# A change to a kernel

A Trainium2 kernel in raw Bass. Each change is traced through the code before it is run; then its result is given, and at the end why.

## The inputs

From the reference program:

~~~python
kernel_name = 'mk_seq_preln_d1_jaxref_r4_e4cb5b'
~~~

The reference program's inputs, by name, type and shape:

~~~text
L0_attn_x: float32 [8, 1024, 256]
L0_attn_ln1_g: float32 [256]
L0_attn_ln1_b: float32 [256]
L0_attn_ln2_g: float32 [256]
L0_attn_ln2_b: float32 [256]
L0_attn_Wr: float32 [256, 256]
L0_attn_Ww: float32 [256, 256]
L0_attn_Wk: float32 [256, 256]
L0_attn_Wv: float32 [256, 256]
L0_attn_Wo: float32 [256, 256]
L0_attn_time_decay: float32 [256]
L0_attn_time_first: float32 [256]
L0_attn_Wkey: float32 [1024, 256]
L0_attn_Wval: float32 [256, 1024]
L0_attn_Wrec: float32 [256, 256]
L0_ffn_expert_sel: float32 [32, 256]
L0_ffn_keys: float32 [32, 256, 128]
L0_ffn_values: float32 [32, 128, 256]
~~~

## The kernel

This version passes the check below. Parts that the changes do not touch are left out, as marked.

~~~python
from contextlib import ExitStack
import numpy as np
import concourse.bass as bass
from concourse import mybir
F32 = mybir.dt.float32
F32R = mybir.dt.float32r
BF16 = mybir.dt.bfloat16
U32 = mybir.dt.uint32
I32 = mybir.dt.int32
ALU = mybir.AluOpType
ACT = mybir.ActivationFunctionType
AX_X = mybir.AxisListType.X
P = 128
LN_EPS = 1e-5
WKV_EPS = 1e-8
B, S, D, F = 8, 1024, 256, 1024
E, DE, TOPK = 32, 128, 4
N = B * S
TILE = 512
NT = N // TILE
J = TILE // P
KD = D // P
KF = F // P
assert S == 2 * TILE and D == 256
ROW = D + TOPK
BLOCK = 256
SUB = BLOCK // P
MAIN = N - TILE
LIST = MAIN + BLOCK
OVERFLOW = E * LIST
EMPTY = OVERFLOW + TOPK * TILE
LIST_ROWS = EMPTY + BLOCK
assert (TOPK + 1) * (MAIN - TILE + 1) > MAIN * TOPK
RING = 8
UNIT = P
EARLY = ((N - TILE) * TOPK - E * (UNIT - 1)) // UNIT // (SUB * RING) * RING
UNITS = -(-((N * TOPK - E) // UNIT + E) // (SUB * RING)) * SUB * RING
# ... lines 38 to 43 stand in the diff
LOADS = 8
ROUND_FIRST = 6
FILLS = 4
FILL_SP = 16
FILL_RINGS = (E - FILL_SP) // FILLS
HEAD = SUB * RING
assert FILL_SP == FILLS * FILL_RINGS and HEAD <= EARLY * SUB
LIST_ENDS, PLANNED = 1, 2
LATE_Y = RING // 2 * SUB * D
EXPERT_WORDS = RING * SUB * D + RING // 2 * SUB * (2 * KD * DE + ROW + 2 * KD * P + 2 * P) + SUB * TOPK + RING * SUB
RESID_PIECES = 4
RESID_PIECE = N // P // RESID_PIECES
RESID_AHEAD = 2
PART = E // LOADS
SPACED = 2 * OUT_ROWS
C_IDENT, C_TRI, C_EXPERT, C_LIST, C_OUTROW, C_BLOCK = 0, 128, 256, 288, 320, 336
C_END = C_BLOCK + UNITS
def after(eng, sem, count):
    if isinstance(count, int) and count <= 0:
        return
    eng.wait_ge(sem, count)
def program(nc, x, w_time, w_out, w_rec, w_key, w_val, ln_params, decay_in, sel_in, expert_in,
            consts_in, out, lists, expert_rows, residual):
    with ExitStack() as whole:
        def sem(name):
            return whole.enter_context(nc.semaphore(name))
        def keep(name, shape, dt=F32):
            return whole.enter_context(nc.sbuf_tensor(name, shape, dt))
        consts = keep("consts", [P, C_END])
        gates = keep("gates", [P, N // P, TOPK])
        list_end = keep("list_end", [P, E])
        count = keep("count", [P, E])
        full = keep("full", [P, E])
        zeros = keep("zeros", [P, ROW])
# ... lines 78 to 92 left out
        plan_row = keep("plan_row", [P, UNITS], I32)
        plan_mark = keep("plan_mark", [P, UNITS])
        fill_row = keep("fill_row", [P, E], I32)
        plan_ready, plan_read = sem("plan_ready"), sem("plan_read")
        rows_odd = keep("rows_odd", [P, J, ROW])
        slot = keep("slot", [P, 2, J * TOPK], U32)
        experts_at = nc.sbuf_base
        plan_scratch_at, experts_end = experts_at + LATE_Y * 4, experts_at + EXPERT_WORDS * 4
        experts_split, filled, last_scattered, area_cleared = (
            sem(n) for n in ("experts_split", "filled", "last_scattered", "area_cleared"))
        scattered = [sem(f"scattered_{h}") for h in ("even", "odd")]
# ... lines 104 to 109 left out
        with ExitStack() as combine:
            summing = combine_phase(nc, combine, sem, locals())
            with nc.Block() as block:
                @block.sync
                def _(sp):
# ... lines 115 to 118 left out
                def _(pe):
# ... lines 120 to 123 left out
                def _(act):
# ... lines 125 to 128 left out
                def _(dve):
# ... lines 130 to 133 left out
                def _(pool):
# ... lines 135 to 140 left out
def mix_phase(nc, mix, sem, g):
    x, out = g["x"], g["out"]
    consts, gates, list_end, zeros = g["consts"], g["gates"], g["list_end"], g["zeros"]
    count, full = g["count"], g["full"]
    ones_bf, tri_bf, ident = g["ones_bf"], g["tri_bf"], g["ident"]
    residual, lists = g["residual"], g["lists"]
    values_hi, experts_lo, experts_raw = g["values_hi"], g["experts_lo"], g["experts_raw"]
    plan_ready, resid, resid_loaded = g["plan_ready"], g["resid"], g["resid_loaded"]
    plan_read = g["plan_read"]
    plan_expert, plan_row, plan_mark, fill_row = (g[n] for n in ("plan_expert", "plan_row", "plan_mark",
                                                                 "fill_row"))
    slot, scattered, last_scattered, filled, area_cleared, experts_split = (
        g[n] for n in ("slot", "scattered", "last_scattered", "filled", "area_cleared", "experts_split"))
# ... lines 154 to 205 left out
    xp = sb("xp", [P, 2, J, D])
# ... lines 207 to 227 left out
    chosen = sb("chosen", [P, J * TOPK, E])
    mask = sb("mask", [P, J, E], BF16)
    place = sb("place", [P, J, E])
    slot_f = sb("slot_f", [P, J * TOPK])
    out_row = sb("out_row", [P, J, TOPK])
    expert = sb("expert", [P, J, TOPK])
# ... lines 234 to 266 left out
    x1_stored = per("x1_stored_even x1_stored_odd")
# ... lines 268 to 277 left out
        y_ready, xp_ready, xn2_ready, xn2t_ready, klo_ready, cm_ready, x1_ready, x3_ready = per(
            "xn1_ready xn1t_ready ku_ready ev_ready den_ready num_ready carry_ready rden_ready "
            "thn_ready "
            "y_ready xp_ready xn2_ready xn2t_ready klo_ready cm_ready x1_ready x3_ready")
# ... lines 282 to 297 left out
    def landed(eng, sems, p, pair, back, each=1):
        after(eng, sems[(p - back) % 2], 16 * each * (pair + (p - back) // 2 + 1))
    STEPS = NT + 3
    OUTPUTS_AT, RANKS_AT, ROUTE_AT, ROUTE_LATE, YLOW_AT = 4, 5, 3, 4, 6
    def stages(t):
        if not isinstance(t, int):
            return True, True, True, True, True
        return t < NT, 1 <= t <= NT, 2 <= t <= NT + 1, t + 1 < NT, 3 <= t <= NT + 2
    def run(eng, step):
        for t in range(4):
            step(t, t % 2, t // 2)
        with eng.Fori(2, NT // 2 - 1) as pair:
            step(2 * pair, 0, pair)
            step(2 * pair + 1, 1, pair)
        for t in range(NT - 2, STEPS):
# ... lines 313 to 315 left out
    def on_sync(sp):
        sp.dma_start(x_sb[:, 0], x[0:TILE, :].rearrange("(j p) d -> p j d", p=P)).then_inc(x_loaded[0], 16)
        for name, to, source in (("decay", decay[:], "decay_in"), ("ln", ln[:], "ln_params"),
                                 ("t", raw_t[:], "w_time"), ("consts", consts[:], "consts_in"),
                                 ("o", raw_o[:], "w_out"), ("k", raw_k[:], "w_key"),
                                 ("r", raw_r[:], "w_rec"), ("v", raw_v[:], "w_val"),
                                 ("sel", sel[:], "sel_in")):
# ... lines 323 to 327 left out
        for row in range(OVERFLOW, LIST_ROWS, UNIT):
            sp.dma_start(lists[row:row + UNIT, :], zeros[:]).then_inc(area_cleared, 16)
        def step(t, p, pair):
            has_t, has_u, has_v, has_next, _ = stages(t)
            if has_next and not (isinstance(t, int) and t == 0):
                after(sp, xx_ready, t)
                sp.dma_start(x_sb[:, 1 - p], x[bass.ds((t + 1) * TILE, TILE), :]
                             .rearrange("(j p) d -> p j d", p=P)).then_inc(x_loaded[1 - p], 16)
            if has_v:
                after(sp, x1_ready, t - 1)
                sp.dma_start(residual[bass.ds((t - 2) * TILE, TILE), :]
                             .rearrange("(j p) d -> p j d", p=P), xp[:, p]).then_inc(x1_stored[p], 16)
            if isinstance(t, int) and t == NT:
                sp.wait_ge(o_ready, NT)
                sp.wait_ge(xp_ready, NT)
                sp.wait_ge(t2_ready, 2 * NT)
                for n in range(LOADS):
                    sp.dma_start(experts_raw[:, part(n), :], g["expert_in"][:, part(n), :]
                                 ).then_inc(experts_loaded[n], 16)
        run(sp, step)
        for stored in x1_stored:
            sp.wait_ge(stored, 16 * NT // 2)
        sp.wait_ge(val_ready, NT)
        for n in range(RESID_AHEAD):
            load_resid(sp, resid, residual, resid_loaded[0], n)
    def on_tensor(pe):
# ... lines 354 to 366 left out
        def t1(tile, q):
            after(pe, xn1_ready, tile + 1)
            after(pe, xn2t_ready, 2 * tile - 2)
            for k in range(KD):
                transposes(TR, xn1[:, q], k, t1_ready)
        def step(t, p, pair):
            has_t, has_u, has_v, has_next, _ = stages(t)
            U, V = t - 1, t - 2
            opening, closing = (isinstance(t, int) and t == n for n in (NT - 1, NT))
# ... lines 376 to 383 left out
            def branch_transposes():
                if has_v:
# ... lines 386 to 388 left out
                    for j in range(J):
                        for m in range(KD):
                            at = (j % 2) * D + m * P
                            mm = pe.transpose(ps[:, MISC + j // 2, at:at + P], th_c[:, m, j * P:(j + 1) * P], ident)
# ... lines 393 to 410 left out
            if has_t:
                for m in range(8):
                    if isinstance(t, int) and t == 1 and m < 2:
                        continue
                    if m == 0:
                        after(pe, xn1t_ready, 2 * t + 2)
                        after(pe, kr_ready, KF * (t - 1) - 1)
                        after(pe, rank_used, t - 2)
                    elif m == 1:
                        after(pe, kr_ready, KF * (t - 1))
# ... lines 421 to 445 left out
            def key(m):
# ... lines 447 to 450 left out
                if m < 2:
                    if has_t:
                        pe.wait_ge(ku_ready, 2 * t + m + 1)
                    elif m == 0:
                        after(pe, kr_ready, KF * U - 1)
                        pe.wait_ge(rank_used, V)
                    else:
                        after(pe, kr_ready, KF * U)
# ... lines 459 to 466 left out
            if has_v:
                after(pe, x3_ready, V + 1)
# ... lines 469 to 474 left out
            if has_u:
# ... lines 476 to 478 left out
                after(pe, x1_ready, U)
# ... lines 480 to 561 left out
    def plan_sums(pe):
        pe.wait_ge(plan_counts, 1)
        for n, lhs in enumerate((ones_bf[0:PARTS, :], spread[:, 0, :])):
# ... lines 565 to 568 left out
    def on_scalar(act):
# ... lines 570 to 579 left out
        def step(t, p, pair):
            has_t, has_u, has_v, has_next, _ = stages(t)
            U, V = t - 1, t - 2
            last = isinstance(t, int) and V == NT - 1
            opening = isinstance(t, int) and t == NT - 1
# ... lines 585 to 633 left out
            def square(m):
                if has_u:
                    act.wait_ge(kr_ready, KF * U + m + 1)
                    after(act, klo_ready, KF * U + m + 1 - KRING)
                    act.activation(ksq[:, m % KRING, :], kr[:, m % KRING, :], ACT.Square).then_inc(ksq_ready, 1)
                    act.activation(k_hi[:, m, :], kr[:, m % KRING, :], ACT.Square).then_inc(khi_ready, 1)
            def exponentials():
                if has_v:
                    act.wait_ge(logits_ready, V + 1)
                    after(act, mask_ready, V)
# ... lines 644 to 664 left out
            if has_v:
                landed(act, scattered, p, pair, 4, J * TOPK)
# ... lines 667 to 675 left out
            if has_next and not (isinstance(t, int) and t == 0):
                after(act, xp_ready, t)
                ln_apply(0, xn1[:, 1 - p], x_sb[:, 1 - p], t + 1, xn1_ready)
            if has_t:
                exponentials()
            square(3)
            if not has_t:
                exponentials()
            relu(7)
            if has_u:
                for m in range(KD):
                    act.wait_ge(rec_ready, KD * U + m + 1)
                    if isinstance(t, int) and U == 0 and m == 0:
                        act.wait_ge(setup_v, 5)
                    ins = act.activation(th_c[:, m, :], ps[:, MISC + m, :], ACT.Tanh, scale=0.5,
                                         bias=rec_bias[:, m:m + 1])
                ins.then_inc(thc_ready, 1)
            if opening:
                y_high()
            if has_next:
                hi1(t + 1)
            square(4)
            square(5)
            if not opening:
                y_high()
            square(6)
            square(7)
            if isinstance(t, int) and t == 0:
                for n, (hi, raw) in enumerate(((wk_hi, raw_k), (wr_hi, raw_r), (wv_hi, raw_v))):
                    act.wait_ge(folded, n + 1)
                    act.activation(hi[:], raw[:], ACT.Copy).then_inc(split_hi, 1)
        def round_experts(first, end):
            act.wait_ge(val_ready, NT)
            for n in range(first, end):
                act.wait_ge(experts_loaded[n], 16)
                act.activation(values_hi[:, part(n), :], experts_raw[:, part(n), KD * DE:],
                               ACT.Copy).then_inc(experts_rounded, 1)
        run(act, step)
    over_step = sem("over_step")
    place_summed = sem("place_summed")
    plan = []
    def on_vector(dve):
        def settled(s, n):
            settled_on(dve, s, n)
        def ln_stats(n, src, tile):
            after(dve, rs_ready[n], tile)
            for j in range(J):
                ins = dve.bn_stats(stats[:, n, j, :], src[:, j, :])
            ins.then_inc(stats_ready[n], 1)
        def ln_aggr(n, tile):
            settled(stats_ready[n], tile + 1)
            for j in range(J):
                ins = dve.bn_aggr(mv[:, n, j, :], stats[:, n, j, :])
            ins.then_inc(mv_ready[n], 1)
        def lo1(tile):
            for k in range(KD):
                dve.wait_ge(hi1_ready, 2 * tile + k + 1)
                dve.tensor_tensor(xn1t_lo[:, k, :], ps[:, TR + k, :], xn1t_hi[:, k, :].bitcast(F32),
                                  ALU.subtract).then_inc(xn1t_ready, 1)
        def split(hi, lo, raw, n):
            dve.wait_ge(split_hi, n + 1)
            dve.tensor_tensor(lo[:], raw[:], hi[:].bitcast(F32),
                              ALU.subtract).then_inc(split_lo, 1)
        def split_experts(first, end):
            for n in range(first, end):
                dve.wait_ge(experts_rounded, n + 1)
                dve.tensor_tensor(experts_lo[:, part(n), KD * DE:], experts_raw[:, part(n), KD * DE:],
                                  values_hi[:, part(n), :].bitcast(F32),
                                  ALU.subtract).then_inc(experts_split, 1)
        SPLIT_FIRST = 6
        def split_last(dve):
            split_experts(SPLIT_FIRST, LOADS)
        def first_norm_stats(tile, q):
            ln_stats(0, x_sb[:, q], tile)
            ln_aggr(0, tile)
        def step(t, p, pair):
            has_t, has_u, has_v, has_next, _ = stages(t)
            U, V = t - 1, t - 2
            opening, closing = (isinstance(t, int) and t == n for n in (NT - 1, NT))
            if isinstance(t, int) and t == 0:
# ... lines 756 to 758 left out
                dve.memset(zeros[:], 0.0).then_inc(setup_v, 1)
# ... lines 760 to 778 left out
                dve.tensor_copy(out_row[:], consts[:, C_OUTROW:C_OUTROW + J * TOPK]
# ... lines 780 to 802 left out
            if has_u:
                dve.wait_ge(o_ready, U + 1)
                landed(dve, x1_stored, p, pair, 3)
                after(dve, x3_ready, U - 1)
# ... lines 807 to 838 left out
            if isinstance(t, int) and V == NT - 1:
                overflow_homes()
                plan_head()
                dve.wait_ge(rs_ready[2], NT)
# ... lines 843 to 917 left out
        def route(t, p, pair, V):
# ... lines 919 to 930 left out
            dve.tensor_copy(gates[:, bass.ds(V * J, J), :], top8[:, :, 0:TOPK])
            after_route(3)
            dve.tensor_copy(expert[:], top8_at[:, :, 0:TOPK]).then_inc(route_step, 1)
            after_route(4)
            landed(dve, scattered, p, pair, 4, J * TOPK)
# ... lines 936 to 938 left out
            dve.tensor_scalar(out_row[:], out_row[:], float(TILE * TOPK), None, ALU.add)
            after(dve, placed_ready, V)
            dve.tensor_tensor(
                chosen[:].rearrange("p (j k) e -> p j k e", j=J),
                consts[:, C_EXPERT:C_EXPERT + E].unsqueeze(1).unsqueeze(1).broadcast_to([P, J, TOPK, E]),
                expert[:].unsqueeze(3).broadcast_to([P, J, TOPK, E]),
# ... lines 945 to 949 left out
        def route_slots(t, p, pair, V):
# ... lines 951 to 957 left out
            if isinstance(t, int) and V == NT - 1:
                overflow()
            elif isinstance(V, int) and V >= NT - 3:
                dve.wait_ge(place_ready, V + 1)
                dve.tensor_tensor(chosen[:].rearrange("p (j k) e -> p j k e", j=J),
                                  chosen[:].rearrange("p (j k) e -> p j k e", j=J),
                                  place[:].unsqueeze(2).broadcast_to([P, J, TOPK, E]),
# ... lines 965 to 968 left out
            landed(dve, scattered, p, pair, 4, J * TOPK)
            dve.tensor_copy(slot[:, p, :], slot_f[:]).then_inc(slot_ready, 1)
            if isinstance(t, int) and V == NT - 1:
# ... lines 972 to 980 left out
        def overflow_homes():
            first = consts[:, C_LIST:C_LIST + E]
            dve.wait_ge(rank_used, NT - 1)
# ... lines 984 to 986 left out
            chained_over(dve.tensor_tensor_scan(full_before[:], zeros[:, 0:E], full[:], 0.0, ALU.add, ALU.add))
            chained_over(dve.tensor_tensor(full_before[:], full_before[:], full[:], ALU.subtract))
            chained_over(dve.tensor_scalar(shift[:], full_before[:], float(TILE), float(OVERFLOW - MAIN),
# ... lines 990 to 992 left out
            chained_over(dve.tensor_scalar(blocks_i[:], blocks_i[:], UNIT.bit_length() - 1, None,
# ... lines 994 to 997 left out
            dve.tensor_copy(full_late[:, 0:E], zeros[:, 0:E])
            chained_over(dve.tensor_copy(full_late[:, E:PARTS], full[:]))
        def overflow():
            dve.wait_ge(place_ready, NT)
# ... lines 1002 to 1007 left out
            dve.tensor_tensor(chosen[:].rearrange("p (j k) e -> p j k e", j=J),
                              chosen[:].rearrange("p (j k) e -> p j k e", j=J),
                              place[:].unsqueeze(2).broadcast_to([P, J, TOPK, E]),
                              ALU.mult).then_inc(placed_ready, 1)
        def list_ends():
            first = consts[:, C_LIST:C_LIST + E]
            dve.wait_ge(rank_used, NT)
            chained_over(dve.tensor_tensor(count[:], list_end[:], first, ALU.subtract))
            chained_over(dve.tensor_scalar(upto[:], count[:], float(MAIN), None, ALU.min))
            dve.tensor_tensor(fill_row[:], upto[:], first, ALU.add).then_inc(plan_ready, 1)
# ... lines 1018 to 1022 left out
        def plan_head():
            passing = chosen[:, 0:HEAD, :]
            at = [P, HEAD, E]
            unit = consts[:, C_BLOCK:C_BLOCK + HEAD]
            dve.wait_ge(slot_ready, NT - 1)
            chained(dve.tensor_tensor_scan(upto[:], zeros[:, 0:E], early[:], 0.0, ALU.add, ALU.add))
            chained(dve.tensor_tensor(passing, unit.unsqueeze(2).broadcast_to(at),
                                      upto[:].unsqueeze(1).broadcast_to(at), ALU.is_ge))
# ... lines 1031 to 1033 left out
            chained(dve.tensor_tensor(passing, passing, upto[:].unsqueeze(1).broadcast_to(at), ALU.mult))
# ... lines 1035 to 1037 left out
            chained(dve.scalar_tensor_tensor(plan_row[:, 0:HEAD], head_first[:], float(UNIT), slot_f[:],
                                             ALU.mult, ALU.add))
        def plan_begin(dve):
            dve.wait_ge(plan_ready, LIST_ENDS)
            chained(dve.tensor_scalar(blocks_i[:], count[:], float(UNIT - 1), None, ALU.add))
            chained(dve.tensor_scalar(blocks_i[:], blocks_i[:], UNIT.bit_length() - 1, None,
# ... lines 1044 to 1048 left out
            chained(dve.tensor_tensor_scan(units_upto[:], zeros[:, 0:PARTS], units[:], 0.0, ALU.add, ALU.add))
            for c, row in enumerate((units_upto, offset, full_late)):
                chained(dve.tensor_tensor(diag[:, c, :], row[0:PARTS, :], ident[0:PARTS, 0:PARTS], ALU.mult))
# ... lines 1052 to 1065 left out
        def plan_experts(dve):
# ... lines 1067 to 1070 left out
            chained(dve.scalar_tensor_tensor(pr[:], pb[:], float(UNIT), pt[:], ALU.mult, ALU.add))
        def plan_rows(dve):
            chained(dve.scalar_tensor_tensor(pt[:], pf[:], float(TILE), pt[:], ALU.mult, ALU.subtract))
            chained(dve.tensor_scalar(pt[:], pt[:], float(OVERFLOW - MAIN), None, ALU.add))
            chained(dve.scalar_tensor_tensor(pt[:], pb[:], float(MAIN // UNIT), pt[:], ALU.is_ge, ALU.mult))
# ... lines 1076 to 1078 left out
            dve.tensor_tensor(plan_row[:, HEAD:UNITS], pr[:], pt[:], ALU.add).then_inc(plan_ready, 1)
        run(dve, step)
        plan.extend((split_last, plan_begin, plan_counted, plan_experts, plan_rows))
    def on_gpsimd(pool):
# ... lines 1083 to 1094 left out
        def ln0_scale(tile, q):
# ... lines 1096 to 1110 left out
            after(pool, xp_ready, tile - 1)
# ... lines 1112 to 1119 left out
        def scatter(t, q, first, last):
            if not stages(t)[4]:
                return
            if first == 0:
                if isinstance(t, int) and t == NT + 2:
                    pool.wait_ge(area_cleared, 16 * (LIST_ROWS - OVERFLOW) // UNIT)
                settled_on(pool, slot_ready, t - 2)
            for n in range(first, last):
                pool.indirect_dma_start(
                    lists, bass.IndirectOffsetOnAxis(ap=slot[:, q, n:n + 1], axis=0),
                    rows[q][:, n // TOPK, :], None).then_inc(
                        last_scattered if isinstance(t, int) and t == NT + 2 else scattered[q], 16)
        def step(t, p, pair):
            has_t, has_u, has_v, has_next, _ = stages(t)
            U, V = t - 1, t - 2
            if isinstance(t, int) and t == 0:
                ln0_scale(t, 0)
            opening, closing, ending = (isinstance(t, int) and t == n for n in (NT - 1, NT, NT + 1))
            def places(tile):
                pool.wait_ge(place_ready, tile + 1)
                pool.tensor_tensor(chosen[:].rearrange("p (j k) e -> p j k e", j=J),
                                   chosen[:].rearrange("p (j k) e -> p j k e", j=J),
                                   place[:].unsqueeze(2).broadcast_to([P, J, TOPK, E]),
                                   ALU.mult).then_inc(placed_ready, 1)
            if has_u:
                ln_scale(1, U)
                if isinstance(t, int) and U == 0:
                    split(1, wr_hi, wr_lo, raw_r)
                    split(2, wv_hi, wv_lo, raw_v)
            ahead = 4 if ending else 2
            scatter(t, 1 - p, 0, ahead)
            if has_u:
                pool.wait_ge(xn2_ready, J * (U + 1))
                pool.tensor_tensor(xp[:, 1 - p], xp[:, 1 - p], x_sb[:, 1 - p], ALU.add).then_inc(xx_ready, 1)
            if has_v:
                if not isinstance(V, int) or V > 0:
                    settled_on(pool, x3_ready, V)
                ln_scale(2, V)
            scatter(t, 1 - p, ahead, 6)
            if has_next:
                ln0_scale(t + 1, 1 - p)
            scatter(t, 1 - p, 6, 8)
            if has_t:
                for m in range(KD):
                    pool.wait_ge(thn_ready, 2 * t + m + 1)
                    pool.wait_ge(rden_ready, 2 * t + m + 1)
                    pool.tensor_tensor(th_r[:, m, :], th_r[:, m, :], u[:, m, :],
                                       ALU.mult).then_inc(yprod_ready, 1)
            scatter(t, 1 - p, 8, 16)
            if isinstance(t, int) and t == 0:
                split(0, wk_hi, wk_lo, raw_k)
            if has_v and not opening and not (isinstance(V, int) and V >= NT - 3):
                places(V)
        run(pool, step)
    return on_sync, on_tensor, on_scalar, on_vector, on_gpsimd, plan_sums, plan
def expert_phase(nc, scope, sem, g):
    ident, plan_ready = g["ident"], g["plan_ready"]
    plan_expert, plan_row, plan_mark = g["plan_expert"], g["plan_row"], g["plan_mark"]
    lists, expert_rows = g["lists"], g["expert_rows"]
    scattered, last_scattered, filled, area_cleared, experts_split = (
        g[n] for n in ("scattered", "last_scattered", "filled", "area_cleared", "experts_split"))
    fill_row, zeros = g["fill_row"], g["zeros"]
# ... lines 1182 to 1184 left out
    def sems(name, n):
        return [sem(f"{name}_{i}") for i in range(n)]
    values_hi, experts_lo, experts_raw = g["values_hi"], g["experts_lo"], g["experts_raw"]
    plan_read, (plan_sums, plan) = g["plan_read"], g["mixing"][5:]
    SLOTS = RING // 2
# ... lines 1190 to 1192 left out
    keys = sb("keys", [P, SLOTS, SUB, 2, KD * DE], F32R)
    xr = sb("xr", [P, SLOTS, SUB, ROW])
    xt_hi, xt_lo = (sb(f"xt_{h}", [P, SLOTS, KD, BLOCK], F32R) for h in ("hi", "lo"))
    h_hi, h_lo = (sb(f"h_{h}", [P, SLOTS, BLOCK], F32R) for h in ("hi", "lo"))
    mark = sb("mark", [P, SUB, TOPK])
# ... lines 1198 to 1200 left out
    XT, H, Y = 0, SLOTS, SLOTS + HBANKS
    rows_loaded = sems("rows_loaded", SLOTS)
    sent, pe_step = g["sent"], g["pe_step"]
    (keyhi_ready, keylo_ready, xhi_ready, x_ready, hhi_ready, h_ready, ycopy_ready, mark_ready,
     dest_ready) = (sem(n) for n in ("keyhi_ready keylo_ready xhi_ready x_ready hhi_ready "
                                     "h_ready ycopy_ready mark_ready dest_ready").split())
    def loop(eng, step, drain=0):
        with eng.Fori(1, NSTEPS // RING) as ring:
            for r in range(RING):
                step(RING * ring + r, r, ring)
        for i in range(NSTEPS, NSTEPS + drain):
            step(i, i % RING, i // RING)
    def raw_keys(e):
        return experts_raw[:, bass.ds(e, 1), 0:KD * DE].rearrange("p a w -> p (a w)")
    def of_units(eng, table, step, top):
        _, values = nc.values_load_multi_w_load_instructions(
            table[0:1, bass.ds(step * SUB, SUB)], engines=(eng.engine,), min_val=0, max_val=top,
            skip_runtime_bounds_check_because="make_plan writes all of the table, bounded, ahead of plan_ready")
        return values
    def enters(i):
        return not isinstance(i, int) or i < NSTEPS
    def lagging(i, lag):
        return not isinstance(i, int) or lag <= i < NSTEPS + lag
    def settled_on(eng, s, n, also=None):
        if isinstance(n, int):
            eng.wait_ge(s, n)
            if also:
                eng.wait_ge(also, n)
        else:
            with eng.register() as value:
                eng.reg_mov(value, n)
                eng.wait_ge(plan_ready, 1)
                eng.wait_ge(s, value)
                if also:
                    eng.wait_ge(also, value)
    def fill(eng, first):
        _, at = nc.values_load_multi_w_load_instructions(
            fill_row[0:1, first:first + FILLS], engines=(eng.engine,), min_val=0, max_val=OVERFLOW - UNIT)
# ... lines 1239 to 1268 stand in the diff
    def on_tensor(pe):
        def step(i, r, ring):
            if lagging(i, Y_LAG):
                b, q = i - Y_LAG, (r - Y_LAG) % SLOTS
                experts = of_units(pe, plan_expert, b, E - 1)
                pe.wait_ge(h_ready, b + 1)
                after(pe, ycopy_ready, b - YBANKS + 1)
                for s, e in enumerate(experts):
                    v_hi = values_hi[:, bass.ds(e, 1), :].rearrange("p a w -> p (a w)")
                    v_lo = experts_lo[:, bass.ds(e, 1), KD * DE:].rearrange("p a w -> p (a w)")
                    cols = ps[:, Y + q % YBANKS, s * D:(s + 1) * D]
                    c = slice(s * P, (s + 1) * P)
                    pe.matmul(cols, h_hi[:, q, c], v_hi, start=True, stop=False)
                    pe.matmul(cols, h_hi[:, q, c], v_lo, start=False, stop=False)
                    mm = pe.matmul(cols, h_lo[:, q, c], v_hi, start=False, stop=True)
            if enters(i):
                pe.wait_ge(rows_loaded[r % SLOTS], 16 * SUB * (2 * ring + r // SLOTS + 1))
                for k in range(KD):
                    for s in range(SUB):
                        mm = pe.transpose(ps[:, XT + r % SLOTS, k * BLOCK + s * P:k * BLOCK + (s + 1) * P],
                                          xr[:, r % SLOTS, s, k * P:(k + 1) * P], ident)
            if lagging(i, H_LAG):
                b, q = i - H_LAG, (r - H_LAG) % SLOTS
                pe.wait_ge(keylo_ready, b + 1)
                pe.wait_ge(x_ready, b + 1)
                after(pe, h_ready, b - HBANKS + 1)
                for s in range(SUB):
                    c = slice(s * P, (s + 1) * P)
                    n = 0
                    for k in range(KD):
                        for half, m in ((0, xt_hi), (0, xt_lo), (1, xt_hi)):
                            mm = pe.matmul(ps[:, H + q % HBANKS, c],
                                           keys[:, q, s, half, k * DE:(k + 1) * DE],
                                           m[:, q, k, c], start=n == 0, stop=n == 3 * KD - 1)
                            n += 1
            mm.then_inc(pe_step, 1)
        pe.wait_ge(plan_ready, LIST_ENDS)
        for i in range(RING):
            if i == 2:
                plan_sums(pe)
            if i == Y_LAG:
                pe.wait_ge(plan_read, 1)
                pe.wait_ge(experts_split, LOADS)
            step(i, i, 0)
# ... lines 1313 to 1325 stand in the diff
                for s, e in enumerate(experts):
                    ins = act.activation(keys[:, q, s, 0, :], raw_keys(e), ACT.Copy)
                ins.then_inc(keyhi_ready, 1)
                act.wait_ge(pe_step, i + 1)
                act.activation(xt_hi[:, q].rearrange("p k b -> p (k b)"), ps[:, XT + q, :],
                               ACT.Copy).then_inc(xhi_ready, 1)
            if lagging(i, H_LAG):
                b, q = i - H_LAG, (r - H_LAG) % SLOTS
                act.wait_ge(pe_step, b + H_LAG + 1)
                act.activation(h_hi[:, q, :], ps[:, H + q % HBANKS, 0:BLOCK], ACT.Relu).then_inc(hhi_ready, 1)
            if lagging(i, Y_LAG):
                b, q = i - Y_LAG, (r - Y_LAG) % RING
                act.wait_ge(pe_step, b + Y_LAG + 1)
# ... lines 1339 to 1354 stand in the diff
        expert = {}
        def step(i, r, ring):
            if lagging(i, K_LAG):
                b, q = i - K_LAG, (r - K_LAG) % SLOTS
                if r == 0:
                    expert[b % RING if isinstance(b, int) else RING - 1] = of_units(dve, plan_expert, b, E - 1)
                dve.wait_ge(keyhi_ready, b + 1)
                for s, e in enumerate(expert[(r - K_LAG) % RING]):
                    ins = dve.tensor_tensor(keys[:, q, s, 1, :], raw_keys(e), keys[:, q, s, 0, :].bitcast(F32),
                                            ALU.subtract)
                ins.then_inc(keylo_ready, 1)
            if enters(i):
                q = r % SLOTS
                dve.wait_ge(rows_loaded[r % SLOTS], 16 * SUB * (2 * ring + r // SLOTS + 1))
                after(dve, dest_ready, i)
                dve.tensor_tensor(mark[:], xr[:, q, :, D:ROW],
                                  plan_mark[:, bass.ds(i * SUB, SUB)].unsqueeze(2).broadcast_to([P, SUB, TOPK]),
                                  ALU.subtract).then_inc(mark_ready, 1)
                dve.wait_ge(xhi_ready, i + 1)
                dve.tensor_tensor(xt_lo[:, q].rearrange("p k b -> p (k b)"), ps[:, XT + q, :],
                                  xt_hi[:, q].rearrange("p k b -> p (k b)").bitcast(F32),
                                  ALU.subtract).then_inc(x_ready, 1)
                if r < RING - 1:
                    expert[r] = of_units(dve, plan_expert, i, E - 1)
            if lagging(i, H_LAG):
                b, q = i - H_LAG, (r - H_LAG) % SLOTS
                dve.wait_ge(hhi_ready, b + 1)
                dve.scalar_tensor_tensor(h_lo[:, q, :], ps[:, H + q % HBANKS, 0:BLOCK], 0.0,
                                         h_hi[:, q, :].bitcast(F32), ALU.max, ALU.subtract
                                         ).then_inc(h_ready, 1)
            if enters(i):
                after(dve, sent[r], 16 * SUB * ring)
                dve.wait_ge(mark_ready, i + 1)
                dve.tensor_reduce(dest[:, r, :], mark[:], AX_X, ALU.min,
                                  apply_absolute_value=True).then_inc(dest_ready, 1)
# ... lines 1390 to 1396 left out
        dve.wait_ge(plan_ready, PLANNED)
        loop(dve, step, drain=H_LAG)
    def on_gpsimd(pool):
        def step(i, r, ring):
            settled_on(pool, ycopy_ready, i + 1, dest_ready)
            for s in range(SUB):
                pool.indirect_dma_start(
                    expert_rows, bass.IndirectOffsetOnAxis(ap=dest[:, r, s:s + 1], axis=0), y[:, r, s, :],
                    None, bounds_check=OUT_ROWS - 1, oob_is_err=False).then_inc(sent[r], 16)
# ... lines 1406 to 1408 left out
        pool.wait_ge(last_scattered, 16 * J * TOPK)
        for r in range(RING):
            pool.wait_ge(sent[r], 16 * SUB * NSTEPS // RING)
    return on_sync, on_tensor, on_scalar, on_vector, on_gpsimd
def combine_phase(nc, scope, sem, g):
# ... lines 1414 to 1418 left out
    ye = scope.enter_context(nc.sbuf_tensor("ye", [P, DEPTH, GROUPS, TOPK, D], F32))
    ye_loaded = [sem(f"ye_loaded_{r}") for r in range(DEPTH)]
    stored = sem("stored")
    sum_step, diag_ready, pair_ready = (sem(n) for n in ("sum_step", "diag_ready", "pair_ready"))
    ident = g["ident"]
    ALONE, PAIR = 2, TOPK - 2
# ... lines 1425 to 1430 left out
    def loop(eng, step):
        for i in range(DEPTH):
            step(i, i, 0)
        with eng.Fori(1, STEPS // DEPTH) as ring:
            for r in range(DEPTH):
                step(DEPTH * ring + r, r, ring)
    def on_sync(sp):
        def step(i, r, ring):
            tokens = GROUPS * P
            after(sp, sum_step, ADDS * (i - DEPTH + 1))
            sp.dma_start(ye[:, r], expert_rows[bass.ds(i * (tokens * TOPK), tokens * TOPK), :]
                         .rearrange("(g p k) d -> p g k d", p=P, k=TOPK)).then_inc(ye_loaded[r], 16)
        for r in range(RING):
            sp.wait_ge(sent[r], 16 * SUB * NSTEPS // RING)
        loop(sp, step)
    def on_vector(dve):
        def step(i, r, ring):
            if r == 0:
                first = isinstance(ring, int) and ring == 0
                dve.wait_ge(resid_loaded[not first], 16 * (RESID_AHEAD if first else RESID_PIECES - RESID_AHEAD))
            dve.wait_ge(ye_loaded[r], 16 * (ring + 1))
            for k in range(ALONE + 1):
                if k == ALONE:
                    dve.wait_ge(pair_ready, i + 1)
                for j in range(GROUPS):
                    if k > 0:
                        dve.wait_ge(sum_step, ADDS * i + (k - 1) * GROUPS + j + 1)
                    acc = resid[:, bass.ds(i * GROUPS + j, 1), :].rearrange("p a d -> p (a d)")
                    if k < ALONE:
                        dve.scalar_tensor_tensor(
                            acc, ye[:, r, j, k, :],
                            gates[:, bass.ds(i * GROUPS + j, 1), k:k + 1].rearrange("p a b -> p (a b)"),
                            acc, ALU.mult, ALU.add).then_inc(sum_step, 1)
                    else:
                        dve.tensor_tensor(acc, ps[:, r % BANKS, j * D:(j + 1) * D], acc,
                                          ALU.add).then_inc(sum_step, 1)
        loop(dve, step)
    def on_tensor(pe):
        def step(i, r, ring):
            pe.wait_ge(diag_ready, i + 1)
            pe.wait_ge(ye_loaded[r], 16 * (ring + 1))
            after(pe, sum_step, ADDS * (i - BANKS + 1))
            for j in range(GROUPS):
                for n in range(PAIR):
                    mm = pe.matmul(ps[:, r % BANKS, j * D:(j + 1) * D], diag[:, r % DIAGS, j, n, :],
                                   ye[:, r, j, ALONE + n, :], start=n == 0, stop=n == PAIR - 1)
            mm.then_inc(pair_ready, 1)
        loop(pe, step)
    def on_scalar(act):
        def diagonals(i, r):
            after(act, pair_ready, i - DIAGS + 1)
            for j in range(GROUPS):
                for n in range(PAIR):
                    ins = act.activation(
                        diag[:, r % DIAGS, j, n, :], ident, ACT.Copy,
                        scale=gates[:, bass.ds(i * GROUPS + j, 1), ALONE + n:ALONE + n + 1]
                        .rearrange("p a b -> p (a b)"))
            ins.then_inc(diag_ready, 1)
        def step(i, r, ring):
            diagonals(i, r)
            if isinstance(i, int) and i == 0:
                return
            store(i - 1, (r - 1) % DEPTH, ring if r else ring - 1)
        def store(i, r, ring):
            act.wait_ge(sum_step, ADDS * (i + 1))
            act.dma_start(out[bass.ds(i * (GROUPS * P), GROUPS * P), :].rearrange("(g p) d -> p g d", p=P),
                          resid[:, bass.ds(i * GROUPS, GROUPS), :]).then_inc(stored, 16)
# ... lines 1498 to 1500 left out
        act.wait_ge(stored, 16 * STEPS)
    return on_sync, on_tensor, on_scalar, on_vector
def kernel(**inputs):
# ... lines 1504 to 1508 left out
    consts = np.zeros((P, C_END), np.float32)
# ... lines 1510 to 1514 left out
    consts[:, C_OUTROW:C_OUTROW + J * TOPK] = ((np.arange(J)[None, :, None] * P + p[:, None, None]) * TOPK
                                              + np.arange(TOPK) + SPACED).reshape(P, -1)
# ... lines 1517 to 1533 left out
    for name, v in laid.items():
        arrays[f"in_{name}"] = np.ascontiguousarray(v)
        args[name] = nc.dram_tensor(f"in_{name}", v.shape, mybir.dt.from_np(v.dtype), kind="ExternalInput").ap()
    args["out"] = nc.dram_tensor("out_dram", (N, D), F32, kind="ExternalOutput").ap()
    args["lists"] = nc.dram_tensor("lists", (LIST_ROWS, ROW), F32, kind="Internal").ap()
    args["expert_rows"] = nc.dram_tensor("expert_rows", (N * TOPK, D), F32, kind="Internal").ap()
    args["residual"] = nc.dram_tensor("residual", (N, D), F32, kind="Internal").ap()
# ... lines 1541 to 1543 left out
~~~

## The check

Each version is built for the chip and then run in the instruction-level simulator with its race detector on. The run must end, and the outputs must be finite and agree with the reference within bounds. A version can fail by a data race, a semaphore race, a deadlock, NaN or inf, wrong values, a read of memory that it has not written, or a refusal by the build. The simulator fills memory that was never written with NaN and refuses most reads of bytes that still belong to an earlier tile. The race detector takes semaphore waits and drains, with what follows from them, as order. Queue order serves between TensorE's matmuls and transposes, except in the row-tile case below; on another engine it does not order a compute instruction's write after an earlier compute instruction's read, whatever the distance. It also counts as data races, when nothing orders them, two engines on one PSUM bank and 32-partition quadrant, reads included; two matmuls from different row tiles of one tiling mode into one bank and quadrant; and two Pool instructions in which different Q7 cores both read or both write the same 16 partitions, the cores being counted from each operand's start partition. A wait on an engine's compute instruction covers its earlier compute instructions. Most reads of SBUF or PSUM bytes last written under another tensor's name are refused, padding included.

## Change 1, to the kernel above

~~~diff
--- before.py
+++ after.py
@@ -38,6 +38,7 @@
 NSTEPS = UNITS // SUB
 K_LAG, H_LAG, Y_LAG = 1, 2, 4
 LAST_STEP = NSTEPS + Y_LAG
+ROWS_AHEAD = 2
 NBLOCKS = UNITS
 OUT_ROWS = N * TOPK
 W = KD * DE + D
@@ -1239,30 +1240,10 @@
         for row in at:
             eng.dma_start(lists[bass.ds(row, UNIT), :], zeros[:]).then_inc(filled, 16)
     def on_sync(sp):
-        def step(i, r, ring):
-            at = of_units(sp, plan_row, i, LIST_ROWS - UNIT)
-            after(sp, x_ready, i - SLOTS + 1)
-            for s, row in enumerate(at):
-                sp.dma_start(xr[:, r % SLOTS, s, :], lists[bass.ds(row, UNIT), :]
-                             ).then_inc(rows_loaded[r % SLOTS], 16)
         sp.wait_ge(plan_ready, LIST_ENDS)
-        sp.wait_ge(scattered[0], 16 * NT // 2 * J * TOPK)
-        sp.wait_ge(scattered[1], 16 * (NT // 2 - 1) * J * TOPK)
-        for i in range(FILL_RINGS * RING):
-            if i == RING:
-                sp.wait_ge(plan_ready, PLANNED)
-            step(i, i % RING, i // RING)
-            if i % RING == RING - 1:
-                fill(sp, i // RING * FILLS)
-        with sp.Fori(FILL_RINGS, EARLY // RING) as ring:
-            for r in range(RING):
-                step(RING * ring + r, r, ring)
-        sp.wait_ge(last_scattered, 16 * J * TOPK)
-        sp.wait_ge(filled, 16 * E)
-        sp.wait_ge(area_cleared, 16 * (LIST_ROWS - OVERFLOW) // UNIT)
-        with sp.Fori(EARLY // RING, NSTEPS // RING) as ring:
-            for r in range(RING):
-                step(RING * ring + r, r, ring)
+        for n in range(E // FILLS):
+            after(sp, x_ready, RING // 2 * n)
+            fill(sp, n * FILLS)
         sp.wait_ge(pe_step, LAST_STEP)
         for n in range(RESID_AHEAD, RESID_PIECES):
             load_resid(sp, resid, residual, resid_loaded[1], n)
@@ -1313,13 +1294,7 @@
         pe.wait_ge(plan_ready, PLANNED)
         loop(pe, step, drain=Y_LAG)
     def on_scalar(act):
-        ends = []
         def step(i, r, ring):
-            fills = isinstance(i, int) and i < FILL_RINGS * RING
-            if fills and r == 0:
-                e = FILL_SP + i // RING * FILLS
-                _, ends[:] = nc.values_load_multi_w_load_instructions(
-                    fill_row[0:1, e:e + FILLS], engines=(act.engine,), min_val=0, max_val=OVERFLOW - UNIT)
             if enters(i):
                 q = r % SLOTS
                 experts = of_units(act, plan_expert, i, E - 1)
@@ -1339,16 +1314,35 @@
                 after(act, sent[q], 16 * SUB * (ring if r >= Y_LAG else ring - 1))
                 act.activation(y[:, q].rearrange("p s d -> p (s d)"), ps[:, Y + q % YBANKS, :],
                                ACT.Copy).then_inc(ycopy_ready, 1)
-            if fills and r % (RING // FILLS) == 1:
-                act.dma_start(lists[bass.ds(ends[r // (RING // FILLS)], UNIT), :], zeros[:]).then_inc(filled, 16)
+        def load_rows(i, r, ring):
+            after(act, x_ready, i - SLOTS + 1)
+            for s, row in enumerate(of_units(act, plan_row, i, LIST_ROWS - UNIT)):
+                act.dma_start(xr[:, r % SLOTS, s, :], lists[bass.ds(row, UNIT), :]
+                              ).then_inc(rows_loaded[r % SLOTS], 16)
+        def ring_of(i, r, ring):
+            if i == RING - ROWS_AHEAD if isinstance(i, int) else False:
+                act.wait_ge(plan_ready, PLANNED)
+            step(i, r, ring)
+            if not isinstance(i, int) or i + ROWS_AHEAD < NSTEPS:
+                load_rows(i + ROWS_AHEAD, (r + ROWS_AHEAD) % RING, ring + (r + ROWS_AHEAD) // RING)
         act.wait_ge(plan_ready, LIST_ENDS)
-        for i in range(FILL_RINGS * RING):
-            if i == RING:
-                act.wait_ge(plan_ready, PLANNED)
-            step(i, i % RING, i // RING)
-        with act.Fori(FILL_RINGS, NSTEPS // RING) as ring:
+        act.wait_ge(scattered[0], 16 * NT // 2 * J * TOPK)
+        act.wait_ge(scattered[1], 16 * (NT // 2 - 1) * J * TOPK)
+        for i in range(ROWS_AHEAD):
+            load_rows(i, i, 0)
+        for i in range(RING):
+            ring_of(i, i, 0)
+        with act.Fori(1, EARLY // RING - 1) as ring:
             for r in range(RING):
-                step(RING * ring + r, r, ring)
+                ring_of(RING * ring + r, r, ring)
+        act.wait_ge(last_scattered, 16 * J * TOPK)
+        act.wait_ge(filled, 16 * E)
+        act.wait_ge(area_cleared, 16 * (LIST_ROWS - OVERFLOW) // UNIT)
+        with act.Fori(EARLY // RING - 1, NSTEPS // RING - 1) as ring:
+            for r in range(RING):
+                ring_of(RING * ring + r, r, ring)
+        for i in range(NSTEPS - RING, NSTEPS):
+            ring_of(i, i % RING, i // RING)
         for i in range(NSTEPS, NSTEPS + Y_LAG):
             step(i, i % RING, i // RING)
     def on_vector(dve):
~~~

### Trace

1. Hunks in order.
 - `ROWS_AHEAD = 2` is new.
 - `on_sync` loses every load of `xr`, the waits on `scattered`, `last_scattered`, `filled` and `area_cleared`, and its `PLANNED` wait. It now issues all eight groups of `fill`, each behind `x_ready`.
 - `on_scalar` loses its sixteen fills. It gains `load_rows` (DMA `lists` -> `xr`, `rows_loaded`), `ring_of`, the waits that sync had, and a `PLANNED` wait at step 6.
 - Its loop is re-split into rings 0, 1..11, 12..16 and the last eight steps.

2. Constants. N = 8192, NT = 16, MAIN = 7680. EARLY = (30720 - 4064)//128 = 208, //16 = 13, *8 = 104. UNITS = 255 + 32 = 287, rounded up to 288, so NSTEPS = 144. RING = 8, SLOTS = 4, HEAD = 16 units, which is steps 0..7. `EARLY // RING` = 13 and `NSTEPS // RING` = 18.

3. Does every step get exactly one load?
 - The prologue loads 0 and 1, and ring 0 loads 2..9.
 - `Fori(1, 12)` covers steps 8..95 and loads 10..97. `Fori(12, 17)` covers 96..135 and loads 98..137.
 - The tail covers 136..143 and loads 138..143, because `i + ROWS_AHEAD < NSTEPS` stops it.
 - At r = 6 the slot is 0 and the ring is ring + 1, as `(r + ROWS_AHEAD) // RING` gives. Each slot gets 32 per use, which matches `16 * SUB * (2 * ring + r // SLOTS + 1)`: for step 8, 32 * 3 = 96 after uses 0, 4 and 8.
 The coverage is complete.

4. Are late rows read too early? Units from step 104 on may hold the last tile or filled rows. The three waits stand before ring 12, whose first load is step 98. The last load before them is 97, below 104. `filled` reaches 8 * 4 * 16 = 512 = 16 * E, and `area_cleared` reaches 18 * 16. These reads are ordered.

5. Can a fill now collide with a scatter, since sync no longer waits for `scattered`? The target is `upto + first`, with `upto` = min(count, MAIN), and `count` comes from `list_end` after `rank_used` NT. Rows of an expert's list scattered from the first fifteen tiles lie below that end, and they number at most 7680 = MAIN. The fill covers the 128 rows from the end and stays inside LIST = 7936. The address sets are disjoint. The early loads read full units below the end as well.

6. Is `xr` reused safely inside the phase? `load_rows(i + 2)` waits `x_ready` >= i - 1. That is the `xt_lo` subtraction of step i - 2, the former user of slot (i + 2) % 4. It follows the `mark` subtraction on the same engine, and through `xhi_ready` and `pe_step` it follows the transposes. For i = 2 the load of step 4 waits for 1. This closes on `after(act, x_ready, i - SLOTS + 1)`.

7. Can ScalarE starve itself? After step i it waits for `x_ready` i - 1. DVE's step i - 2 needs `xhi_ready` i - 1 and `keyhi_ready` i - 2, both already given. PE's step i + 1 needs rows that were issued after step i - 1. Sync's fills wait for at most `x_ready` 28, and the first wait on `filled` comes after step 95. There is no cycle here.

8. What of `PLANNED` at step 6? Previously ScalarE waited after step 7. Now `plan_rows` must finish before DVE's step 6, since that step needs `xhi_ready` 7 from the ScalarE step behind the wait. PE takes `plan_sums` at i == 2 and `plan_read` at 4, so the middle stages come early. The place of `plan_rows` is in lines 1390 to 1396, left out. A hang is possible, but no printed line shows one.

9. Which orders did the old issuer of `xr` carry from the mixing phase? Sync ended that phase with `for stored in x1_stored: sp.wait_ge(stored, 16 * NT // 2)` and `sp.wait_ge(val_ready, NT)`. Only afterwards did it write `xr`. The stores read `xp[:, p]` by DMA at t = 2..17. The final two are t = 16 (tile 14, `xp[:, 0]`) and t = 17 (tile 15, `xp[:, 1]`).

10. Does ScalarE know those two stores are complete?
 - Its waits are `plan_ready` 1, `scattered[0]` 2048 and `scattered[1]` 1792, and before them, in `round_experts`, each `experts_loaded` at 16.
 - `plan_ready` comes from DVE. DVE's last wait on the stores is `landed(dve, x1_stored, p, pair, 3)` at t = 16: sems[1] at 16 * (8 - 2 + 1) = 112, the seventh odd store, t = 15. The one before, at t = 15, covers even t = 14. Neither reaches t = 16 or 17.
 - `scattered` counts pool DMAs that read `rows`, and they carry nothing about `x1_stored`.
 - The Trainium skill's DMA page gives the completion semaphore as the ordering a kernel author has, so issue of the store alone proves nothing.

11. Does `xr` share bytes with `xp`? `experts_at = nc.sbuf_base` places the expert region over the mixing tensors, and `xp` comes from the mixing `sb`. The addresses are in lines left out. Word counts per partition:
 - `experts_raw` 32 * 512 = 16384
 - `values_hi` 8192
 - EXPERT_WORDS 16440
 - first half of `resid` 8192
 Together these are 49208, plus a few thousand words of kept tensors, against about 53248 (208 KiB). So `xp`, 2048 words, nearly has to lie under something of the expert phase. `experts_raw` is loaded at t = NT while `xp` is live, and `values_hi` is written with no wait on `x1_stored`. That leaves `resid` or the expert region.

12. Would the older code have tolerated `xp` in the expert region? The `xt_hi` write waits for `pe_step`, which waits for `rows_loaded`, which sync raised after its `x1_stored` waits. `xt`, `h`, `y` and `xr` were thus all covered by sync's history; among these tensors only the first `keys` writes were not. An overlay of `xp` there was legal before. Now `rows_loaded` comes from ScalarE's DMAs, and the whole chain loses those waits, not `xr` alone. Any expert tensor over `xp[:, 1]` is first written with no order after the last store's read.

13. The new operands are legal: ScalarE may issue plain DMAs, `lists` and `xr` are both F32, and `plan_row` steps 0..7 are written by `plan_head` before `plan_ready` 1. SBUF does not grow.

14. Weighing. Loop coverage, slot counts, fills and late waits all close. The open faults are the lost `x1_stored` order, which becomes a data race on every schedule if `xp` lies under the expert tensors, and the earlier `PLANNED` wait, which hangs only if `plan_rows` stands late on DVE. The first is met earliest, at the `xr` loads of steps 0 and 1 or the writes chained to them. The forecast is a data race between the last residual stores reading `xp` and the expert-phase writes; the unseen addresses leave room for a pass.

Verdict before the run: it fails with a data race (chance of passing: 36 in 100).

### Result

The version failed with a data race.

~~~text
RaceCondition: Single-core race (core 0)
WRITE(keys) without proper synchronization with prior op READ(xp) that updates x1_stored_odd to 128, but this WRITE only waited on x1_stored_odd >= 112. The prior op is SDMA packets on HWDGE queue of SP (qSPDynamicHW) engines 0,1,2,3,4,5,6,7,8,9,10,11,12,13,14,15 (#66 on engine 0).
Prior Instruction I-199 :  SP DMACopy wait:S[x1_ready]>=16 out=[dt.float32@residual_set+1966080:[[256, 128], [32768, 4], [1, 256]]] in=[dt.float32@xp_set+1024:[[2048, 128], [256, 4], [1, 256]]] queue=qSPDynamicHW mode=Copy oob_is_err=True cce_op=AluOpType.bypass single_packet=False ant_dge_precooked=True  update:S[x1_stored_odd]+=16
Current Instruction I-5569 : ACT Activation out=[dt.float32r@keys_set+1024:[[4096, 128], [1, 256]]] in=[dt.float32@experts_raw_51_set:R[Activation_tmp_5567][[16384, 128], [1, 256]], 0, 1, 0] func=ActivationFunctionType.Copy 
~~~

## Trying a fix

Steps 9, 10 and 12 found this fault: the write of `keys` slot 1 (`keys_set+1024`) by ScalarE knows `x1_stored_odd` only to 112, while the last odd store of `xp` brings 128. ScalarE must take over sync's closing waits before its expert phase, where `x1_stored` is in scope.

~~~diff
--- before.py
+++ after.py
@@ -713,4 +713,7 @@
                                ACT.Copy).then_inc(experts_rounded, 1)
         run(act, step)
+        for stored in x1_stored:
+            act.wait_ge(stored, 16 * NT // 2)
+        act.wait_ge(val_ready, NT)
     over_step = sem("over_step")
     place_summed = sem("place_summed")
~~~

Both parities then reach 128 on ScalarE before `keys`, and its `xr` loads carry that order through `rows_loaded` to TensorE and VectorE. The stores need only `x1_ready` 16, produced without ScalarE's later work, so the waits should end. No space or count changes. The main risk is the `PLANNED` wait before step 6: a late `plan_rows` in the left-out VectorE lines would deadlock. Another order that sync alone carried may also show. Chance of passing: 72 in 100.

The patched version passed the check.

The run confirms the missing `x1_stored` order; the patched version was not run on a chip. No `PLANNED` hang showed. The patch cures the fault, giving up ScalarE's overlap with the last stores. "must" is too strong: VectorE could wait before `list_ends`. "need only `x1_ready` 16" is false: the odd store also follows SyncE's `o_ready`, `xp_ready` and `t2_ready` waits. The added `val_ready` wait was not tested alone.

## Why change 1 failed

By the DMA page of the Trainium skill, an engine knows that a DMA is done from its full completion semaphore; here ScalarE's waits up to the write showed `x1_stored_odd` only at 112. Before the change ACT's step 0 waited on `pe_step`, PE on `rows_loaded`, and SyncE's loads came after its `x1_stored` waits, so step 1's write to `keys` inherited them. The message shows that `keys` overlaps `xp`. A chip has the same hole: a late store could write `keys` data into `residual`. How often is not run.

The trace in hindsight. The forecast was right. Steps 9, 10 and 12 decided it. The 112, the 49208 words and the loop ranges recount correctly. One detail of step 1 is false: the first `fill` group is not behind `x_ready`, because `after` returns without a wait at count 0. Nothing later rests on it. Step 10 also goes too far in saying that `scattered` carries nothing about `x1_stored`: the scatters follow `slot_ready`, so they carry the counts that VectorE had waited for. Step 11 rested on left-out addresses and inferred the overlay from a space total; the message confirms it, with `keys` over `xp`. Step 12 excepted the first `keys` writes from the old cover, which fits: the reported write belongs to step 1. The doubt of step 8, a hang at the earlier `PLANNED` wait, rested on left-out lines; the patched version keeps that wait and passes, so the hang is not there.

To carry over. When DMA loads move to another issuing engine over reused SBUF, list every wait in the old issuer's history, including those of the phase before, and check that each one which an access of the new issuer, of its loads or of an engine chained behind them needs still reaches that access by some path.
